# A change to a kernel

A Trainium2 kernel in raw Bass. Each change is traced through the code before it is run; then its result is given, and at the end why.

## The inputs

From the reference program:

~~~python
kernel_name = 'mk_cond_resid_d2_seqx_r4_99b236'
~~~

The reference program's inputs, by name, type and shape:

~~~text
x: float32 [32, 64, 1024]
itok_B_2_6: int32 [32]
condB_codebook: float32 [32]
L0_cond_W_gate: float32 [2752, 1024]
L0_cond_W_up: float32 [2752, 1024]
L0_cond_W_down: float32 [1024, 2752]
L0_cond_A_gate: float32 [1, 16, 16, 1024]
L0_cond_B_gate: float32 [1, 16, 2752, 16]
L0_cond_A_up: float32 [1, 16, 16, 1024]
L0_cond_B_up: float32 [1, 16, 2752, 16]
L0_cond_A_down: float32 [1, 16, 16, 2752]
L0_cond_B_down: float32 [1, 16, 1024, 16]
L1_cond_weight: float32 [1024, 1024]
L1_cond_scale_log: float32 [1024, 8, 1]
L1_cond_lora_A: float32 [64, 1024]
L1_cond_lora_B: float32 [1024, 64]
~~~

## The kernel

This version passes the check below. Parts that the changes do not touch are left out, as marked.

~~~python
import concourse.bass as bass
from concourse import mybir
from contextlib import ExitStack
F32 = mybir.dt.float32
F32R = mybir.dt.float32r
I32 = mybir.dt.int32
U8 = mybir.dt.uint8
ALU = mybir.AluOpType
ACT = mybir.ActivationFunctionType
AX = mybir.AxisListType
P = 128
BATCH, SEQ, H = 32, 64, 1024
F = 2752
RANK, NADAPT = 16, 16
LRANK = 64
NCODE = 32
TG = 512
NG = BATCH * SEQ // TG
BG = TG // SEQ
NPAIR = BG // 2
KT = H // P
NT = F // P
FREST = F - NT * P
FT = NT + 1
FC = 3
HT = H // P
HALF_TG = TG // 2
UNIT = KT * P
U_G0, U_UP0, U_A, U_P = 0, 1, 2, 2
U_M = U_P + 2 * NT
MORE_LOADS = BG // 2 - 1
U_AD = U_M + 1
U_D = U_AD + FC
U_FFN = U_D + FC * HT
SLOTS = 4
LN_B = FT + HT
PIECES = [(256 * i, 256) for i in range(5)] + [(1280, 384), (1664, 384)]
QCOLS = sum(w for _, w in PIECES)
QW = max(w for _, w in PIECES)
NQ = len(PIECES) * NG
assert QCOLS * NG == KT * H and U_FFN % SLOTS == 0
NPIECE = len(PIECES)
BUFFERS = 2
MID = NCODE // 2
QSTEPS = 5 + 2 * (NCODE - 1) + 4
EXP_STEPS = 27
HALF = float(0.5)
LOG2E = 1.4426950408889634
LN2_HI, LN2_LO = 0.693359375, -2.12194440e-4
EXP_POLY = [1.9875691500e-4, 1.3981999507e-3, 8.3334519073e-3, 4.1665795894e-2, 1.6666665459e-1,
            5.0000001201e-1]
ROUND = 12582912.0
def build(nc, x_in, idx_in, code_in, w_in, agu_in, bgu_in, ad_in, bd_in, qw_in, slog_in, qa_in, qb_in,
          mask_gu_in, out):
    ctx = ExitStack()
    with ctx:
        def sb(name, shape, dt=F32):
            return ctx.enter_context(nc.sbuf_tensor(name, shape, dt))
        def sem(name):
            return ctx.enter_context(nc.semaphore(name))
        def dram(name, shape):
            return nc.dram_tensor(name, shape, F32, kind="Internal").ap()
        agu_g = dram("agu_gathered", [NG, 2, P, 2, 4, KT * RANK])
        bgu_g = dram("bgu_gathered", [NG, FT, 2 * RANK, NPAIR, 2 * P])
# ... lines 65 to 90 left out
        q_b, q_b_first = q_out, t_masked[:, 0:PIECES[0][1]]
# ... lines 92 to 103 left out
        def f32(ap):
            return ap.bitcast(F32)
        FIRST_PARTS = (slice(0, 2), slice(2, 4), slice(4, 6), slice(6, KT))
        e_all = x1[:, :, :].rearrange("p a n -> p (a n)").rearrange("p (b n) -> p b n", n=KT * H // P)
        e_scale, e_recip, sn, sr, sp_, s1, s2 = (e_all[:, i, :] for i in range(7))
        sx = e_scale
        def bank(name):
            return ctx.enter_context(nc.psum_tensor(name, [P, TG], F32))
        gate_ps = [bank("gate_ps0"), bank("gate_ps1")]
        up_ps = [bank("up_ps0"), bank("up_ps1")]
        t_ps = bank("t_ps")
        out_ps = [bank("out_ps0"), bank("out_ps1")]
        code_ps = bank("code_ps")[:, 0:NCODE]
        idx_loaded, code_loaded, masks_loaded = sem("idx_loaded"), sem("code_loaded"), sem("masks_loaded")
        slog_loaded, scale_stored = sem("slog_loaded"), sem("scale_stored")
        a_gathered, b_gathered, d_gathered = sem("a_gathered"), sem("b_gathered"), sem("d_gathered")
        w_loaded = [sem("w_loaded0"), sem("w_loaded1")]
        x_loaded = [sem("x_loaded0"), sem("x_loaded1")]
        b_first_loaded = sem("b_first_loaded")
        b_loaded, q_loaded, q_ab_loaded = sem("b_loaded"), sem("q_loaded"), sem("q_ab_loaded")
        q_scale_loaded = sem("q_scale_loaded")
        q_ab_rounded, q_ab_split = sem("q_ab_rounded"), sem("q_ab_split")
        x_first_loaded = [sem(f"x_first_loaded{i}") for i in range(len(FIRST_PARTS))]
        x1_loaded = sem("x1_loaded")
        exp_step = sem("exp_step")
        w_rounded, w_split = sem("w_rounded"), sem("w_split")
        x_rounded, x_split = sem("x_rounded"), sem("x_split")
        b_rounded, b_split = sem("b_rounded"), sem("b_split")
        silu_done, act_rounded = sem("silu_done"), sem("act_rounded")
        prod_done, act_split, evac_done = sem("prod_done"), sem("act_split"), sem("evac_done")
        t_masked_s, t_rounded_s, t_rest_s = sem("t_masked_s"), sem("t_rounded_s"), sem("t_rest_s")
        t_summed = sem("t_summed")
        t_hi_placed, t_lo_placed = sem("t_hi_placed"), sem("t_lo_placed")
        xsum_done = sem("xsum_done")
        x1_stored, x1_free = sem("x1_stored"), sem("x1_free")
        out_stored = [sem("out_stored0"), sem("out_stored1")]
# ... lines 140 to 143 left out
        setup_step, idx_ready, scale_ready = sem("setup_step"), sem("idx_ready"), sem("scale_ready")
        def by_tile(w, slot):
            return w[:, slot, :].rearrange("p (k c) -> p k c", k=KT)
        def is_ad(at):
            return U_AD <= at < U_D
        NARROW = P // 2
        def ad_parts(c):
            raw = raw_by_tile(c, False)
            for h, w in enumerate((w_hi, w_lo)):
                tiles = by_tile(w, c % SLOTS)
                yield tiles[:, :, 0:NARROW], tiles[:, :, NARROW:P], raw[:, :, h * NARROW:(h + 1) * NARROW]
        def raw_by_tile(c, last):
            raw, at = w_raw[:, c % 2, :], c if last else c % U_FFN
            if U_A <= at < U_A + 2 or is_ad(at):
                return raw.rearrange("p (c k) -> p k c", k=KT)
            return raw.rearrange("p (k c) -> p k c", k=KT)
        def loop(engine, end):
            return nc.Fori(0, end, engines=[engine.engine], hint_back_edge=True)
        block = ctx.enter_context(nc.Block())
        @block.sync
        def _(sp):
            def wait(semaphore, value):
                sp.wait_ge(semaphore, value)
                sp.nop(nofuse=True)
            def load_unit(c, half, src):
                if half is not None:
                    wait(w_split, half * 2 + (c - 1))
                sp.dma_start(w_raw[:, c % 2, :], src).then_inc(w_loaded[c % 2], 16)
            def a_gu(g, s):
                return agu_g[bass.ds(g, 1), s, :, :, :, :].rearrange("a p m b n -> (a p) (m b n)")
            def a_d(g, s):
                return ad_g[bass.ds(g, 1), s, :, :, :].rearrange("a p b n -> (a p) (b n)")
            def w_eff(o):
                return weff_d[:, :, o * P:(o + 1) * P]
            def load_x(m, j, src):
                wait(x_split, m - 1)
                sp.dma_start(x_raw[:, j % 2, :], src[:, j, :]).then_inc(x_loaded[j % 2], 16)
            def load_b(n, src, width):
                wait(b_split, n + 1)
                for c in range(3):
                    sp.dma_start(b_raw[32 * c:32 * c + 32, :, 0:width], src).then_inc(b_loaded, 16)
            def adapter(g, b):
                return bass.ds(sp.value_load(idx[0:1, bass.ds(g * BG + b, 1)], min_val=0, max_val=NADAPT - 1), 1)
            def gather_a(g, s, b, one):
                sp.dma_start(agu_g[bass.ds(g, 1), bass.ds(s, 1), :, :, b, :].rearrange("a s p m n -> (a s p) m n"),
                             agu_in[one, :, :, :].rearrange("a p m n -> (a p) m n")).then_inc(a_gathered, 16)
            def gather_b(g, s, b, one):
                rows, pair = slice(b % 2 * RANK, b % 2 * RANK + RANK), bass.ds(s * 2 + b // 2, 1)
                sp.dma_start(bgu_g[bass.ds(g, 1), :, rows, pair, :].rearrange("a t k c n -> (a t) (k c) n"),
                             bgu_in[one, :, :, :].rearrange("a t k n -> (a t) k n")).then_inc(b_gathered, 16)
            def gather_d(g, s, b, one):
                rows, pair = slice(b % 2 * RANK, b % 2 * RANK + RANK), bass.ds(s * 2 + b // 2, 1)
                sp.dma_start(ad_g[bass.ds(g, 1), :, :, bass.ds(s * 4 + b, 1), :].rearrange("a t p b n -> (a t) p (b n)"),
                             ad_in[one, :, :, :].rearrange("a t p n -> (a t) p n")).then_inc(d_gathered, 16)
                sp.dma_start(bd_g[bass.ds(g, 1), :, rows, pair, :].rearrange("a t k c n -> (a t) (k c) n"),
                             bd_in[one, :, :, :].rearrange("a t k n -> (a t) k n")).then_inc(d_gathered, 16)
            sp.dma_start(idx_raw[:, :], idx_in).then_inc(idx_loaded, 16)
            load_unit(U_G0, None, w_in[0, :, :])
            for part, loaded in zip(FIRST_PARTS, x_first_loaded):
                sp.dma_start(x_staged[:, part, :], x_in[0, :, part, :]).then_inc(loaded, 16)
            load_unit(U_UP0, None, w_in[1, :, :])
            wait(idx_ready, 1)
            first = [adapter(0, b) for b in range(BG)]
            def load_a_first(s):
                c = U_A + s
                raw = w_raw[:, c % 2, :].rearrange("p (m b n) -> p m b n", m=2, b=BG // 2)
                wait(w_split, c - 1)
                for b in range(BG // 2):
                    sp.dma_start(raw[:, :, b, :],
                                 agu_in[first[s * (BG // 2) + b], :, :, :].rearrange("a p m n -> (a p) m n")).then_inc(w_loaded[c % 2], 16)
            load_a_first(0)
            for b in range(BG):
                rows = slice(b % 2 * RANK, b % 2 * RANK + RANK)
                sp.dma_start(b_raw[rows, b // 2, :],
                             bgu_in[first[b], 0, :, :].rearrange("a r n -> (a r) n")).then_inc(b_first_loaded, 16)
            load_a_first(1)
            load_unit(4, 0, w_in[4 - U_P, :, :])
            wait(b_first_loaded, 16 * BG)
            for c in range(1, 3):
                sp.dma_start(b_raw[32 * c:32 * c + 32, :, :], b_raw[0:32, :, :]).then_inc(b_loaded, 16)
            for b in range(BG):
                if b == BG // 2:
                    load_unit(5, 0, w_in[5 - U_P, :, :])
                gather_b(0, b // 4, b % 4, first[b])
            def b_source(g, n):
                if n < FT:
                    return bgu_g[bass.ds(g, 1), n, :, :, :].rearrange("a r c n -> (a r) c n")
                return bd_g[bass.ds(g, 1), n - FT, :, :, :].rearrange("a r c n -> (a r) c n")
            def ffn(g, last):
                half = g * (U_FFN // 2)
                def before(c):
                    if 7 <= c <= 5 + 2 * NT and c % 2 == 1:
                        q = (c - 5) // 2
                        load_b(g * LN_B + q, b_source(g, q), 2 * P)
                    if 52 <= c <= 73 and (c - 52) % 3 == 0:
                        n = FT + (c - 52) // 3
                        load_b(g * LN_B + n, b_source(g, n), P)
                    if 50 <= c <= 71 and (c - 50) % 3 == 0:
                        j = (c - 50) // 3
                        if last:
                            if j == 0:
                                wait(x1_stored, 16 * HT)
                            load_x((g + 1) * KT + j, j, x1_d[0, :, :, :])
                        else:
                            load_x((g + 1) * KT + j, j, x_in[bass.ds(g + 1, 1), :, :, :].rearrange("a p k n -> (a p) k n"))
                def unit(c):
                    before(c)
                    if U_AD <= c < U_D:
                        load_unit(c, half, a_d(g, c - U_AD))
                    elif c < U_D:
                        load_unit(c, half, w_in[c - U_P, :, :])
                    elif c < U_FFN:
                        load_unit(c, half, w_in[c - U_P - FC, :, :])
                    elif last:
                        load_unit(c, half, w_eff(c - U_FFN))
                    elif c < U_FFN + U_A:
                        load_unit(c, half, w_in[c - U_FFN, :, :])
                    elif c < U_FFN + SLOTS:
                        load_unit(c, half, a_gu(g + 1, c - U_FFN - U_A))
                    else:
                        load_unit(c, half, w_in[c - U_FFN - U_P, :, :])
                wait(b_gathered, (g + 1) * (16 * BG))
                with loop(sp, 2) as i:
                    for k in range(16):
                        if k % 4 == 0:
                            gather_d(g, i, k // 4, adapter(g, i * 4 + k // 4))
                        if k % 4 == 2 and not last:
                            one = adapter(g + 1, i * 4 + k // 4)
                            gather_a(g + 1, i, k // 4, one)
                            gather_b(g + 1, i, k // 4, one)
                        if k % 2 == 1:
                            q = i * 8 + (k + 1) // 2
                            load_b(g * LN_B + q,
                                   bgu_g[bass.ds(g, 1), bass.ds(q, 1), :, :, :].rearrange("a t r c n -> (a t r) c n"), 2 * P)
                        load_unit(6 + k, half + i * 8,
                                  w_in[bass.ds(i * 16 + (6 + k - U_P), 1), :, :].rearrange("a p n -> (a p) n"))
                wait(d_gathered, (g + 1) * (2 * 16 * BG))
                for c in range(38, U_FFN):
                    unit(c)
                if not last:
                    wait(a_gathered, (g + 1) * (16 * BG))
                for c in range(U_FFN, U_FFN + SLOTS):
                    if last:
                        wait_w_eff(c - U_FFN)
                    unit(c)
                if not last:
                    wait(b_gathered, (g + 2) * (16 * BG))
                    load_b((g + 1) * LN_B, b_source(g + 1, 0), 2 * P)
                    unit(U_FFN + 4)
                    unit(U_FFN + 5)
            def wait_w_eff(o):
                after = sum(at % H >= (o + 1) * P for at, _ in PIECES[-2:])
                wait(weff_stored, 16 * (NQ - after))
            def second(g, last):
                half = NG * (U_FFN // 2) + g * (HT // 2)
                def store(o, cols=slice(0, TG), extra=0, stored=None):
                    wait(evac_done, (NG + g) * HT + (o + 1 + BUFFERS + extra))
                    sp.dma_start(out[bass.ds(g, 1), o, :, cols].rearrange("a p n -> (a p) n"),
                                 x1[:, o % 2, cols]).then_inc(stored or out_stored[o % 2], 16)
                def load(c):
                    if c < HT:
                        wait_w_eff(c)
                    load_unit(c, half, w_eff(c % HT))
                load(SLOTS)
                load(SLOTS + 1)
                if not last:
                    wait(x1_stored, (g + 2) * (16 * HT))
                    wait(weff_stored, 16 * NQ)
                    wait(x_split, (g + NG + 1) * KT)
                    sp.dma_start(x_staged, x1_d[bass.ds(g + 1, 1), :, :, :].rearrange("a p k n -> (a p) k n")).then_inc(x1_loaded, 16)
                for o in range(HT):
                    if last and o == HT - 1:
# ... lines 316 to 334 left out
        def _(pool):
            def wait(semaphore, value):
                pool.wait_ge(semaphore, value)
                pool.nop(nofuse=True)
            def load_adapter(g, i, raw=q_b):
                at, width = PIECES[i]
                for rows in (slice(0, LRANK), slice(LRANK, 2 * LRANK)):
                    pool.dma_start(q_a[rows, :], qa_in[:, bass.ds(g * 8 + at // 256, 1), :].rearrange("r a n -> r (a n)")).then_inc(q_ab_loaded, 16)
                    pool.dma_start(raw[rows, 0:width], qb_in[:, at:at + width]).then_inc(q_ab_loaded, 16)
            pool.sem_inc(x1_free, BUFFERS)
            pool.sem_inc(piece_stored, 1)
            pool.dma_start(e_scale, slog_in).then_inc(slog_loaded, 16)
            pool.dma_start(code[:, :], code_in[0:1, :].to_broadcast([P, NCODE])).then_inc(code_loaded, 16)
            load_adapter(0, 0, q_b_first)
# ... lines 349 to 377 left out
            for n, make in enumerate(chain):
                if n:
                    pool.wait_ge(exp_step, n)
                make().then_inc(exp_step, 1)
            wait(scale_ready, 1)
            pool.dma_start(scale_d[0, :, :], e_scale).then_inc(scale_stored, 16)
            pool.dma_start(scale_d[1, :, :], e_recip).then_inc(scale_stored, 16)
            wait(scale_stored, 32)
            scale_row = scale_d.rearrange("a p n -> a (p n)")
            weff_flat = weff_d.rearrange("p k n -> p (k n)")
            def row(g, i, r):
                at, width = PIECES[i]
                return scale_row[r:r + 1, bass.ds(g * QCOLS + at, width)].to_broadcast([P, width])
            def load_piece(g, i):
                at, width = PIECES[i]
                pool.dma_start(q_w[:, 0:width], qw_in[:, bass.ds(g * QCOLS + at, width)]).then_inc(q_loaded, 16)
                pool.dma_start(q_recip[:, 0:width], row(g, i, 1)).then_inc(q_loaded, 16)
            def load_scale(g, i):
                pool.dma_start(q_scale[:, 0:PIECES[i][1]], row(g, i, 0)).then_inc(q_scale_loaded, 16)
            def store_x1(n, j, dst):
                wait(evac_done, n + 1 + BUFFERS)
                pool.dma_start(dst, x1[:, j % 2, :]).then_inc(x1_stored, 16)
                wait(x1_stored, n * 16 + 16)
                pool.sem_inc(x1_free, 1)
            def fetch_after(g, last, i):
                n = g * NPIECE + i
                if i + 1 < NPIECE or not last:
                    after = (g, i + 1) if i + 1 < NPIECE else (g + 1, 0)
                    wait(delta_done, n + 1)
                    load_adapter(*after)
                    wait(q_step, n * QSTEPS + (3 + QSTEPS))
                    load_piece(*after)
            def finish(g, last, i):
                n, (at, width) = g * NPIECE + i, PIECES[i]
                wait(q_step, n * QSTEPS + 2 * QSTEPS)
                if i + 1 < NPIECE:
                    load_scale(g, i + 1)
                elif not last:
                    load_scale(g + 1, 0)
                pool.dma_start(weff_flat[:, bass.ds(g * QCOLS + at, width)], q_out[:, 0:width]).then_inc(weff_stored, 16)
                wait(weff_stored, n * 16 + 16)
                pool.sem_inc(piece_stored, 1)
            def ffn(g, last):
                for i in range(5):
                    fetch_after(g, last, i)
                    finish(g, last, i)
                for i in range(5, NPIECE):
                    fetch_after(g, last, i)
                    for j in range((i - 5) * 4, (i - 5) * 4 + 4):
                        store_x1(g * HT + j, j, x1_d[bass.ds(g, 1), :, j, :].rearrange("a p n -> (a p) n"))
                    finish(g, last, i)
# ... lines 429 to 435 left out
        def _(act):
            def copy(dst, src):
                return nc.scalar.activation(dst, src, ACT.Copy)
            def round_unit(c, half, last=False):
                act.wait_ge(w_loaded[c % 2], 16 * (half + (c // 2 + 1 + MORE_LOADS)))
                if is_ad(c):
                    for hi, _, raw in ad_parts(c):
                        done = copy(hi, raw)
                else:
                    done = copy(by_tile(w_hi, c % SLOTS), raw_by_tile(c, last))
                done.then_inc(w_rounded, 1)
            def round_x1(g, j):
                act.wait_ge(evac_done, (NG * HT + g * HT) + (j + 1 + BUFFERS))
                copy(x_hi[:, j, :], x_staged[:, j, :]).then_inc(x_rounded, 1)
            def round_b(n, width):
                act.wait_ge(b_loaded, 16 * (3 * n + 2))
                copy(b_stack[:, :, 0:width], b_raw[:, :, 0:width]).then_inc(b_rounded, 1)
            def round_ab(n, width, raw=q_b):
                act.wait_ge(q_ab_loaded, n * 64 + 64)
                copy(qa_stack[:, :], q_a[:, :]).then_inc(q_ab_rounded, 1)
                copy(qb_hi[:, 0:width], raw[:, 0:width]).then_inc(q_ab_rounded, 1)
            def place_t(n, rows_in, sets, dst):
                act.wait_ge(t_masked_s, n + 1)
                copy(t_rounded[0:rows_in, :], t_masked[0:rows_in, :]).then_inc(t_rounded_s, 1)
                act.wait_ge(t_rounded_s, n + 1)
                parts = [(c, m, p) for c in range(2) for m in range(sets) for p in range(2)]
                for c, m, p in parts:
                    rows = slice(32 * (2 * m + p), 32 * (2 * m + p) + 32)
                    source = t_rounded[rows, :].rearrange("r (s p n) -> r s p n", s=2, p=2)[:, :, p, :]
                    last = copy(dst(slice(32 * c, 32 * c + 32), m, p), f32(source))
                last.then_inc(t_hi_placed, 1)
            def gu_dst(rows, m, p):
                return t_gu[rows, m, :, :].rearrange("r (s p) n -> r s p n", s=2)[:, :, p, :]
            def d_dst(rows, m, p):
                return t_d[rows, :, :].rearrange("r (s p) n -> r s p n", s=2)[:, :, p, :]
            def silu_pair(q, k):
                act.wait_ge(act_split, q + 1)
                nc.scalar.activation(gated[:, k % 2, :], gate_ps[k % 2][:, :], ACT.Silu).then_inc(silu_done, 1)
            def round_act(q, k, dst):
                act.wait_ge(prod_done, q + 1 + BUFFERS)
                copy(dst, gated[:, k % 2:k % 2 + 1, :]).then_inc(act_rounded, 1)
            act.wait_ge(w_loaded[0], 16)
            copy(w_hi[:, U_G0, :], w_raw[:, U_G0, :]).then_inc(w_rounded, 1)
            for part, loaded in zip(FIRST_PARTS, x_first_loaded):
                act.wait_ge(loaded, 16)
                for j in range(part.start, part.stop):
                    copy(x_hi[:, j, :], x_staged[:, j, :]).then_inc(x_rounded, 1)
            act.wait_ge(w_loaded[1], 16)
            copy(w_hi[:, U_UP0, :], w_raw[:, U_UP0, :]).then_inc(w_rounded, 1)
            for c in range(U_A, SLOTS):
                round_unit(c, 0)
            round_ab(0, PIECES[0][1], q_b_first)
            def ffn(g, last):
                base, half = g * U_FFN, g * (U_FFN // 2)
                def done(v):
                    act.wait_ge(unit_done, base + (v + 1))
                def paired(q):
                    act.wait_ge(lora_done, g * FT + q + 1)
                done(U_G0)
                round_unit(4, half)
                round_b(g * LN_B, 2 * P)
                done(U_UP0)
                round_unit(5, half)
                done(U_A + 1)
                place_t(2 * g, P, 2, gu_dst)
                round_unit(6, half)
                round_unit(7, half)
                paired(0)
                round_b(g * LN_B + 1, 2 * P)
                silu_pair(g * FT, 0)
                round_act(g * FT, 0, act_hi[:, 0:1, :])
                def pairs(i, at):
                    for k in range(8):
                        act.wait_ge(unit_done, base + i * 8 + (5 + k))
                        round_unit(8 + at * 8 + k, half + (i - at) * 4)
                        if k % 2 == 1:
                            q = i * 4 + (1 + k // 2)
                            paired(q)
                            silu_pair(g * FT + q, 1 + k // 2)
                            round_b(g * LN_B + q + 1, 2 * P)
                            round_act(g * FT + q, 1 + k // 2, act_hi[:, bass.ds(q, 1), :])
                        if k == 4:
                            round_ab(g * NPIECE + i + 1, PIECES[at + 1][1])
                with loop(act, 4) as i:
                    pairs(i, 0)
                pairs(4, 4)
                done(44)
                round_unit(48, half)
                paired(NT)
                act.wait_ge(act_split, g * FT + NT + 1)
                nc.scalar.activation(gated[FREST:P, 1, :], gate_ps[1][0:FREST, :], ACT.Silu).then_inc(silu_done, 1)
                act.wait_ge(prod_done, g * FT + FT + BUFFERS)
                copy(act_hi[0:FREST, NT, :], gated[0:FREST, 1, :]).then_inc(act_rounded, 1)
                for v in (45, 46):
                    done(v)
                    round_unit(v + 4, half)
                done(47)
                place_t(2 * g + 1, NARROW, 1, d_dst)
                round_unit(51, half)
                for it in range(2):
                    for k in range(12):
                        if k % 3 == 2:
                            j = it * 4 + k // 3
                            act.wait_ge(x_loaded[(k // 3) % 2], 16 * (g * 4 + it * 2 + (k // 3 // 2 + 1)))
                            act.wait_ge(xsum_done, g * HT + (j + 1))
                            copy(x_hi[:, slice(j, j + 1), :], x_raw[:, (k // 3) % 2:(k // 3) % 2 + 1, :]).then_inc(x_rounded, 1)
                        act.wait_ge(unit_done, base + it * 12 + (U_D + 1 + k))
                        if k % 3 == 0:
                            round_b(g * LN_B + it * 4 + (FT + k // 3), P)
                        round_unit(52 + it * 12 + k, half, last)
                        if k == 7 and not (last and it):
                            round_ab(g * NPIECE + it + 6, PIECES[(it + 6) % NPIECE][1])
# ... lines 548 to 567 left out
        def _(dve):
            def step(n, ins):
                ins.then_inc(setup_step, 1)
                dve.wait_ge(setup_step, n)
# ... lines 572 to 582 left out
            def split_unit(c, u, last=False):
                dve.wait_ge(w_rounded, u + 1)
                if is_ad(c):
                    for hi, lo, raw in ad_parts(c):
                        done = nc.vector.tensor_tensor(lo, raw, f32(hi), ALU.subtract)
                else:
                    done = nc.vector.tensor_tensor(by_tile(w_lo, c % SLOTS), raw_by_tile(c, last),
                                                   f32(by_tile(w_hi, c % SLOTS)), ALU.subtract)
                done.then_inc(w_split, 1)
            def split_x(m, j, at, staged=False):
                dve.wait_ge(x_rounded, m + 1)
                src = x_staged[:, j:j + 1, :] if staged else x_raw[:, j % 2:j % 2 + 1, :]
                nc.vector.tensor_tensor(x_lo[:, at, :], src, f32(x_hi[:, at, :]),
                                        ALU.subtract).then_inc(x_split, 1)
            def split_ab(n, width, raw=q_b):
                under = slice(LRANK, 2 * LRANK)
                dve.wait_ge(q_ab_rounded, n * 2 + 2)
                nc.vector.tensor_tensor(qa_stack[under, :], q_a[under, :], f32(qa_stack[under, :]),
                                        ALU.subtract).then_inc(q_ab_split, 1)
                nc.vector.tensor_tensor(qb_lo[:, 0:width], raw[:, 0:width], f32(qb_hi[:, 0:width]),
                                        ALU.subtract).then_inc(q_ab_split, 1)
            def split_b(n, width):
                rows = slice(2 * RANK, 4 * RANK)
                dve.wait_ge(b_rounded, n + 1)
                nc.vector.tensor_tensor(b_stack[rows, :, 0:width], b_raw[rows, :, 0:width],
                                        f32(b_stack[rows, :, 0:width]), ALU.subtract).then_inc(b_split, 1)
# ... lines 609 to 627 left out
            chain.append(lambda: nc.vector.tensor_copy(code_ps, code[:, :]))
            def codebook(part):
                for n in range(part.start, part.stop):
                    step(4 + n + 1, chain[n]())
            for j in range(KT):
                split_x(j, j, slice(j, j + 1), staged=True)
                if j == KT // 2 - 1:
                    dve.wait_ge(code_loaded, 16)
                    codebook(range(0, 6))
            split_unit(U_UP0, U_UP0)
            codebook(range(6, 9))
            split_unit(U_A, U_A)
            codebook(range(9, len(chain)))
            split_unit(U_A + 1, U_A + 1)
            dve.wait_ge(unit_done, U_G0 + 1)
            split_unit(4, 4)
            split_ab(0, PIECES[0][1], q_b_first)
            split_b(0, 2 * P)
            dve.wait_ge(exp_step, EXP_STEPS)
            nc.vector.reciprocal(e_recip, e_scale).then_inc(scale_ready, 1)
            def piece_steps(n, width):
                delta, w, acc = q_delta[:, 0:width], q_value[:, 0:width], q_acc[:, 0:width]
                steps = []
                def add(make, after=None, before=None):
                    at = len(steps)
                    need = at if after is None else after
                    def run():
                        if before:
                            before()
                        if need > 0 or at == 0:
                            dve.wait_ge(q_step, n * QSTEPS + (need + QSTEPS))
                        make().then_inc(q_step, 1)
                    steps.append(run)
                def inputs():
                    dve.wait_ge(q_loaded, n * 32 + 32)
                    dve.wait_ge(delta_done, n + 1)
                add(lambda: nc.vector.tensor_scalar(delta, t_ps[:, 0:width], HALF, None, ALU.mult), before=inputs)
                add(lambda: nc.vector.tensor_tensor(w, q_w[:, 0:width], delta, ALU.add))
                add(lambda: nc.vector.tensor_tensor(w, w, q_recip[:, 0:width], ALU.mult))
                add(lambda: nc.vector.tensor_copy(q_acc2[:, 0:width], code[:, MID:MID + 1].to_broadcast([P, width])),
                    after=0)
                add(lambda: nc.vector.tensor_copy(acc, code[:, 0:1].to_broadcast([P, width])), after=0)
                chains = ((acc, 0), (q_acc2[:, 0:width], MID))
                def above(chain, i, after):
                    first = chains[chain][1]
                    add(lambda: nc.vector.tensor_scalar(q_mask[:, 2 * (i % 3) + chain, 0:width], w,
                                                        thr[:, first + i + 1:first + i + 2], None, ALU.is_gt), after=after)
                def take(chain, i, before=None):
                    target, first = chains[chain]
                    code_of = code_ps[:, first + i + 1:first + i + 2]
                    add(lambda: nc.vector.copy_predicated(target, q_mask[:, 2 * (i % 3) + chain, 0:width],
                                                          code_of.to_broadcast([P, width])), after=0, before=before)
                def settle():
                    at = len(steps)
                    def run():
                        dve.wait_ge(q_step, n * QSTEPS + (at + QSTEPS))
                        dve.nop(nofuse=True)
                    return run
                above(0, 0, len(steps))
                above(1, 0, 0)
                for i in range(MID - 1):
                    if i + 1 < MID - 1:
                        above(0, i + 1, 0)
                        above(1, i + 1, len(steps) - 1)
                        take(0, i)
                    else:
                        take(0, i, settle())
                    take(1, i)
                add(lambda: nc.vector.tensor_scalar(q_mask[:, 2 * ((MID - 1) % 3), 0:width], w,
                                                    thr[:, MID:MID + 1], None, ALU.is_gt))
                add(lambda: nc.vector.copy_predicated(acc, q_mask[:, 2 * ((MID - 1) % 3), 0:width],
                                                      q_acc2[:, 0:width]), after=0, before=settle())
                add(lambda: nc.vector.tensor_tensor(acc, acc, w, ALU.subtract))
                add(lambda: nc.vector.tensor_tensor(acc, acc, w, ALU.add))
                add(lambda: nc.vector.tensor_tensor(acc, acc, q_scale[:, 0:width], ALU.mult),
                    before=lambda: dve.wait_ge(q_scale_loaded, n * 16 + 16))
                add(lambda: nc.vector.tensor_tensor(q_out[:, 0:width], acc, delta, ALU.add),
                    before=lambda: dve.wait_ge(piece_stored, n + 1))
                assert len(steps) == QSTEPS
                return steps
            def share(steps, k, of):
                for run in steps[QSTEPS * k // of:QSTEPS * (k + 1) // of]:
                    run()
            def by_half(ap):
                return ap.rearrange("p (a m n) -> p a m n", a=2, n=SEQ)
            def masks(rows):
                mask = mask_gu[rows, :].rearrange("p (a m n) -> p a m n", a=1, n=1)
                return mask.to_broadcast([rows.stop - rows.start, 2, BG // 2, SEQ])
            def place_t(n, rows_in, sets, dst):
                dve.wait_ge(t_rounded_s, n + 1)
                nc.vector.tensor_tensor(t_masked[rows_in, :], t_masked[rows_in, :], f32(t_rounded[rows_in, :]),
                                        ALU.subtract).then_inc(t_rest_s, 1)
                dve.wait_ge(t_rest_s, n + 1)
                for m in range(sets):
                    for p in range(2):
                        rows = slice(32 * (2 * m + p), 32 * (2 * m + p) + 32)
                        source = t_masked[rows, :].rearrange("r (s p n) -> r s p n", s=2, p=2)[:, :, p, :]
                        last = nc.vector.tensor_copy(dst(m, p), source)
                last.then_inc(t_lo_placed, 1)
            LO = slice(4 * RANK, 6 * RANK)
            def place_gu(g):
                rows = slice(0, P)
                nc.vector.tensor_tensor(by_half(t_masked[rows, :]), by_half(t_ps[rows, :]), masks(rows),
                                        ALU.mult).then_inc(t_masked_s, 1)
                place_t(2 * g, rows, 2, lambda m, p: t_gu[LO, m, :, :].rearrange("r (s p) n -> r s p n", s=2)[:, :, p, :])
            def place_d(g):
                rows, under = slice(0, NARROW), slice(NARROW, P)
                nc.vector.tensor_copy(t_masked[rows, :], t_ps[under, :]).then_inc(t_summed, 1)
                dve.wait_ge(t_summed, 2 * g + 1)
                nc.vector.tensor_tensor(t_masked[rows, :], t_masked[rows, :], t_ps[rows, :], ALU.add).then_inc(t_summed, 1)
                dve.wait_ge(t_summed, 2 * g + 2)
                nc.vector.tensor_tensor(by_half(t_masked[rows, :]), by_half(t_masked[rows, :]), masks(rows),
                                        ALU.mult).then_inc(t_masked_s, 1)
                place_t(2 * g + 1, rows, 1, lambda m, p: t_d[LO, :, :].rearrange("r (s p) n -> r s p n", s=2)[:, :, p, :])
            def product(q, k):
                dve.wait_ge(silu_done, q + 1)
                nc.vector.tensor_tensor(gated[:, k % 2, :], gated[:, k % 2, :], up_ps[k % 2][:, :],
                                        ALU.mult).then_inc(prod_done, 1)
            def split_act(q, k, at):
                dve.wait_ge(act_rounded, q + 1)
                nc.vector.tensor_tensor(act_lo[:, at, :], gated[:, k % 2:k % 2 + 1, :], f32(act_hi[:, at, :]),
                                        ALU.subtract).then_inc(act_split, 1)
            def sum_x(j, at):
                nc.vector.tensor_tensor(x1[:, j % 2:j % 2 + 1, :], f32(x_hi[:, at, :]), f32(x_lo[:, at, :]),
                                        ALU.add).then_inc(xsum_done, 1)
            def residual(n, j, at):
                dve.wait_ge(x1_free, n + 1)
                sum_x(j, at)
            def evacuate(n, j, cols=slice(0, TG), of=None):
                dve.wait_ge(xsum_done, n + 1)
                nc.vector.tensor_tensor(x1[:, j % 2, cols], x1[:, j % 2, cols], (of or out_ps[j % 2])[:, cols],
                                        ALU.add).then_inc(evac_done, 1)
            dve.wait_ge(masks_loaded, 16)
            dve.wait_ge(q_ab_split, 2)
            def ffn(g, last):
                base = g * U_FFN
                def done(v):
                    dve.wait_ge(unit_done, base + (v + 1))
                done(U_A + 1)
                place_gu(g)
                split_unit(5, base + 5)
                split_unit(6, base + 6)
                split_unit(7, base + 7)
                split_b(g * LN_B + 1, 2 * P)
                product(g * FT, 0)
                split_act(g * FT, 0, slice(0, 1))
                def pairs(i, at):
                    steps = piece_steps(g * NPIECE + i, 256)
                    for k in range(8):
                        split_unit(8 + at * 8 + k, base + i * 8 + (8 + k))
                        if k % 2 == 1:
                            q = i * 4 + (1 + k // 2)
                            product(g * FT + q, 1 + k // 2)
                            split_b(g * LN_B + q + 1, 2 * P)
                            split_act(g * FT + q, 1 + k // 2, bass.ds(q, 1))
                        share(steps, k, 8)
                        if k == 4:
                            split_ab(g * NPIECE + i + 1, PIECES[at + 1][1])
                with loop(dve, 4) as i:
                    pairs(i, 0)
                pairs(4, 4)
                split_unit(48, base + 48)
                dve.wait_ge(silu_done, g * FT + 22)
                nc.vector.tensor_tensor(gated[0:FREST, 1, :], gated[FREST:P, 1, :], gate_ps[1][FREST:P, :],
                                        ALU.mult).then_inc(prod_done, 1)
                dve.wait_ge(act_rounded, g * FT + 22)
                nc.vector.tensor_tensor(act_hi[FREST:P, NT, :], gated[0:FREST, 1, :],
                                        f32(act_hi[0:FREST, NT, :]), ALU.subtract).then_inc(act_split, 1)
                for v in (45, 46):
                    done(v)
# ... lines 798 to 851 left out
        def _(pe):
            mm = nc.tensor.matmul
            def three(out_ap, w_hi_ap, w_lo_ap, m_hi, m_lo, start, stop=False):
                mm(out_ap, w_hi_ap, m_hi, start=start, stop=False)
                mm(out_ap, w_hi_ap, m_lo, start=False, stop=False)
                return mm(out_ap, w_lo_ap, m_hi, start=False, stop=stop)
            def unit(slot, out_ap, moving, start=True, stop=False, tiles=KT, wait=None, mark=None):
                for k in range(tiles):
                    if wait:
                        wait(k)
                    m_hi, m_lo = moving(k)
                    n = m_hi.shape[0]
                    cols = slice(k * P, (k + 1) * P)
                    last = three(out_ap, w_hi[0:n, slot, cols], w_lo[0:n, slot, cols], m_hi, m_lo,
                                 start and k == 0, stop and k == tiles - 1)
                    if mark:
                        mark(k, last)
                return last
            def stacked(out_ap, slot, k, stop=False):
                cols = slice(k * P, (k + 1) * P)
                mm(out_ap, w_hi[:, slot, cols], act_hi[:, NT, :], start=False, stop=False)
                return mm(out_ap, w_lo[:, slot, cols], act_hi[:, NT, :], start=False, stop=stop)
            def x_moving(k):
                return x_hi[:, k, :], x_lo[:, k, :]
            def lora(out_tile, b_ap, t_ap, stop=True):
                for pair in range(NPAIR):
                    last = mm(out_tile[:, pair * P:(pair + 1) * P], b_ap[:, pair, :], t_ap[:, pair, :],
                              start=False, stop=stop and pair == NPAIR - 1)
                return last
            def delta(n, width, read):
                pe.wait_ge(t_masked_s, read)
                pe.wait_ge(q_ab_split, n * 2 + 2)
                pe.wait_ge(q_step, n * QSTEPS + 1)
                mm(t_ps[:, 0:width], qa_stack[:, :], qb_hi[:, 0:width], start=True, stop=False)
                mm(t_ps[:, 0:width], qa_stack[:, :], qb_lo[:, 0:width], start=False, stop=True).then_inc(delta_done, 1)
            def gate(base, c, q, k):
                pe.wait_ge(w_split, base + c + 1)
                pe.wait_ge(prod_done, q + 1)
                unit(c % SLOTS, gate_ps[k % 2][:, :], x_moving).then_inc(unit_done, 1)
            def up(base, c, k):
                pe.wait_ge(w_split, base + c + 1)
                unit(c % SLOTS, up_ps[k % 2][:, :], x_moving).then_inc(unit_done, 1)
            def lora_pair(k, n_b):
                pe.wait_ge(b_split, n_b + 2)
                lora(gate_ps[k % 2], b_stack[:, :, 0:P], t_gu[:, 0, :, :])
                lora(up_ps[k % 2], b_stack[:, :, P:2 * P], t_gu[:, 1, :, :]).then_inc(lora_done, 1)
            def ffn(g):
# ... lines 899 to 904 left out
                for s in range(2):
                    pe.wait_ge(w_split, base + (U_A + s + 1))
                    cols = slice(s * TG // 2, (s + 1) * TG // 2)
                    for k in range(KT):
# ... lines 909 to 916 left out
                with loop(pe, 5) as i:
                    for k in range(8):
# ... lines 919 to 924 left out
                        else:
                            gate(base + i * 8, 5 + k, g * FT + q + 1, 2 + k // 2)
                pe.wait_ge(b_split, g * LN_B + FT + 1)
                lora(gate_ps[1], b_stack[:, :, 0:P], t_gu[:, 0, :, :], stop=False)
                lora(gate_ps[1], b_stack[:, :, P:2 * P], t_gu[:, 1, :, :]).then_inc(lora_done, 1)
                def act_moving(t):
                    return act_hi[:, t, :], act_lo[:, t, :]
# ... lines 932 to 944 left out
                with loop(pe, 2) as it:
                    for k in range(12):
# ... lines 947 to 955 left out
                        if s == 2:
                            last = stacked(out_ps[jj % 2][:, :], c % SLOTS, NT - s * KT)
                            if k == 2:
                                pe.wait_ge(t_hi_placed, 2 * g + 2)
                                pe.wait_ge(t_lo_placed, 2 * g + 2)
                            pe.wait_ge(b_split, g * LN_B + it * 4 + (FT + jj + 2))
                            last = lora(out_ps[jj % 2], b_stack[:, :, 0:P], t_d[:, :, :])
                        last.then_inc(unit_done, 1)
                        if k == 1:
                            delta(g * NPIECE + it + 5, PIECES[5][1], 2 * g + 2)
            def second(g, last):
                base = NG * U_FFN + g * HT
                for o in range(HT):
                    pe.wait_ge(w_split, base + o + 1)
                    pe.wait_ge(evac_done, g * HT + (NG * HT + o + 1))
                    def wait(k):
                        pe.wait_ge(x_split, NG * KT + g * KT + (k + 1))
                    def mark(k, last):
                        if k < KT - 1:
                            last.then_inc(x_used, 1)
# ... lines 976 to 980 left out
                    else:
                        unit(o % SLOTS, out_ps[o % 2][:, :], x_moving, stop=True, wait=wait if o == 0 else None,
                             mark=mark if o == HT - 1 else None).then_inc(unit_done, 1)
            with loop(pe, NG) as g:
# ... lines 985 to 988 left out
def kernel(**inputs):
# ... lines 990 to 992 left out
    def tiles(w, n_k, n_m):
        return w.reshape(n_m, -1, n_k, P).transpose(0, 3, 2, 1)
    def padded(a, axis, size):
        shape = list(a.shape)
        shape[axis] = size - shape[axis]
        return np.concatenate([a, np.zeros(shape, a.dtype)], axis)
# ... lines 999 to 1003 left out
    FP = FC * KT * P
    gate, up = tiles(w_gate[:whole], KT, NT), tiles(w_up[:whole], KT, NT)
    rest = tiles(np.concatenate([w_gate[whole:], w_up[whole:]]), KT, 1)
    def rest_twice(a):
        return np.concatenate([a, a[..., whole:]], -1)
# ... lines 1009 to 1022 left out
    rows, cols = np.arange(P)[:, None], np.arange(BG)[None, :]
# ... lines 1024 to 1040 left out
    aps = {n: nc.dram_tensor(n, a.shape, mybir.dt.from_np(a.dtype), kind="ExternalInput").ap()
           for n, a in arrays.items()}
    out = nc.dram_tensor("out", [NG, HT, P, TG], F32, kind="ExternalOutput").ap()
# ... lines 1044 to 1047 left out
~~~

## The check

Each version is built for the chip and then run in the instruction-level simulator with its race detector on. The run must end, and the outputs must be finite and agree with the reference within bounds. A version can fail by a data race, a semaphore race, a deadlock, NaN or inf, wrong values, a read of memory that it has not written, or a refusal by the build. The simulator fills memory that was never written with NaN and refuses most reads of bytes that still belong to an earlier tile.

## Change 1, to the kernel above

~~~diff
--- before.py
+++ after.py
@@ -25,6 +25,7 @@
 FC = 3
 HT = H // P
 HALF_TG = TG // 2
+EARLY = 4
 UNIT = KT * P
 U_G0, U_UP0, U_A, U_P = 0, 1, 2, 2
 U_M = U_P + 2 * NT
@@ -119,7 +120,7 @@
         a_gathered, b_gathered, d_gathered = sem("a_gathered"), sem("b_gathered"), sem("d_gathered")
         w_loaded = [sem("w_loaded0"), sem("w_loaded1")]
         x_loaded = [sem("x_loaded0"), sem("x_loaded1")]
-        b_first_loaded = sem("b_first_loaded")
+        b_first_loaded, b_early_gathered = sem("b_first_loaded"), sem("b_early_gathered")
         b_loaded, q_loaded, q_ab_loaded = sem("b_loaded"), sem("q_loaded"), sem("q_ab_loaded")
         q_scale_loaded = sem("q_scale_loaded")
         q_ab_rounded, q_ab_split = sem("q_ab_rounded"), sem("q_ab_split")
@@ -187,10 +188,10 @@
             def gather_a(g, s, b, one):
                 sp.dma_start(agu_g[bass.ds(g, 1), bass.ds(s, 1), :, :, b, :].rearrange("a s p m n -> (a s p) m n"),
                              agu_in[one, :, :, :].rearrange("a p m n -> (a p) m n")).then_inc(a_gathered, 16)
-            def gather_b(g, s, b, one):
+            def gather_b(g, s, b, one, part=slice(0, FT), gathered=b_gathered):
                 rows, pair = slice(b % 2 * RANK, b % 2 * RANK + RANK), bass.ds(s * 2 + b // 2, 1)
-                sp.dma_start(bgu_g[bass.ds(g, 1), :, rows, pair, :].rearrange("a t k c n -> (a t) (k c) n"),
-                             bgu_in[one, :, :, :].rearrange("a t k n -> (a t) k n")).then_inc(b_gathered, 16)
+                sp.dma_start(bgu_g[bass.ds(g, 1), part, rows, pair, :].rearrange("a t k c n -> (a t) (k c) n"),
+                             bgu_in[one, part, :, :].rearrange("a t k n -> (a t) k n")).then_inc(gathered, 16)
             def gather_d(g, s, b, one):
                 rows, pair = slice(b % 2 * RANK, b % 2 * RANK + RANK), bass.ds(s * 2 + b // 2, 1)
                 sp.dma_start(ad_g[bass.ds(g, 1), :, :, bass.ds(s * 4 + b, 1), :].rearrange("a t p b n -> (a t) p (b n)"),
@@ -222,18 +223,22 @@
             for c in range(1, 3):
                 sp.dma_start(b_raw[32 * c:32 * c + 32, :, :], b_raw[0:32, :, :]).then_inc(b_loaded, 16)
             for b in range(BG):
-                if b == BG // 2:
-                    load_unit(5, 0, w_in[5 - U_P, :, :])
-                gather_b(0, b // 4, b % 4, first[b])
+                gather_b(0, b // 4, b % 4, first[b], slice(1, EARLY), b_early_gathered)
+            load_unit(5, 0, w_in[5 - U_P, :, :])
             def b_source(g, n):
                 if n < FT:
                     return bgu_g[bass.ds(g, 1), n, :, :, :].rearrange("a r c n -> (a r) c n")
                 return bd_g[bass.ds(g, 1), n - FT, :, :, :].rearrange("a r c n -> (a r) c n")
+            wait(b_early_gathered, 16 * BG)
+            load_b(1, b_source(0, 1), 2 * P)
+            load_unit(6, 0, w_in[6 - U_P, :, :])
+            for b in range(BG):
+                gather_b(0, b // 4, b % 4, first[b], slice(EARLY, FT))
             def ffn(g, last):
                 half = g * (U_FFN // 2)
                 def before(c):
-                    if 7 <= c <= 5 + 2 * NT and c % 2 == 1:
-                        q = (c - 5) // 2
+                    if 40 <= c <= 4 + 2 * NT and c % 2 == 0:
+                        q = (c - 4) // 2
                         load_b(g * LN_B + q, b_source(g, q), 2 * P)
                     if 52 <= c <= 73 and (c - 52) % 3 == 0:
                         n = FT + (c - 52) // 3
@@ -262,7 +267,6 @@
                         load_unit(c, half, a_gu(g + 1, c - U_FFN - U_A))
                     else:
                         load_unit(c, half, w_in[c - U_FFN - U_P, :, :])
-                wait(b_gathered, (g + 1) * (16 * BG))
                 with loop(sp, 2) as i:
                     for k in range(16):
                         if k % 4 == 0:
@@ -272,13 +276,15 @@
                             gather_a(g + 1, i, k // 4, one)
                             gather_b(g + 1, i, k // 4, one)
                         if k % 2 == 1:
-                            q = i * 8 + (k + 1) // 2
+                            q = i * 8 + (k + 3) // 2
+                            if k == 1:
+                                wait(b_gathered, (g + 1) * (16 * BG))
                             load_b(g * LN_B + q,
                                    bgu_g[bass.ds(g, 1), bass.ds(q, 1), :, :, :].rearrange("a t r c n -> (a t r) c n"), 2 * P)
-                        load_unit(6 + k, half + i * 8,
-                                  w_in[bass.ds(i * 16 + (6 + k - U_P), 1), :, :].rearrange("a p n -> (a p) n"))
+                        load_unit(7 + k, half + i * 8,
+                                  w_in[bass.ds(i * 16 + (7 + k - U_P), 1), :, :].rearrange("a p n -> (a p) n"))
                 wait(d_gathered, (g + 1) * (2 * 16 * BG))
-                for c in range(38, U_FFN):
+                for c in range(39, U_FFN):
                     unit(c)
                 if not last:
                     wait(a_gathered, (g + 1) * (16 * BG))
@@ -291,6 +297,8 @@
                     load_b((g + 1) * LN_B, b_source(g + 1, 0), 2 * P)
                     unit(U_FFN + 4)
                     unit(U_FFN + 5)
+                    load_b((g + 1) * LN_B + 1, b_source(g + 1, 1), 2 * P)
+                    unit(U_FFN + 6)
             def wait_w_eff(o):
                 after = sum(at % H >= (o + 1) * P for at, _ in PIECES[-2:])
                 wait(weff_stored, 16 * (NQ - after))
@@ -482,9 +490,9 @@
                     copy(x_hi[:, j, :], x_staged[:, j, :]).then_inc(x_rounded, 1)
             act.wait_ge(w_loaded[1], 16)
             copy(w_hi[:, U_UP0, :], w_raw[:, U_UP0, :]).then_inc(w_rounded, 1)
-            for c in range(U_A, SLOTS):
-                round_unit(c, 0)
+            round_unit(U_A, 0)
             round_ab(0, PIECES[0][1], q_b_first)
+            round_unit(U_A + 1, 0)
             def ffn(g, last):
                 base, half = g * U_FFN, g * (U_FFN // 2)
                 def done(v):
@@ -494,10 +502,9 @@
                 done(U_G0)
                 round_unit(4, half)
                 round_b(g * LN_B, 2 * P)
-                done(U_UP0)
-                round_unit(5, half)
                 done(U_A + 1)
                 place_t(2 * g, P, 2, gu_dst)
+                round_unit(5, half)
                 round_unit(6, half)
                 round_unit(7, half)
                 paired(0)
@@ -511,8 +518,8 @@
                         if k % 2 == 1:
                             q = i * 4 + (1 + k // 2)
                             paired(q)
+                            round_b(g * LN_B + q + 1, 2 * P)
                             silu_pair(g * FT + q, 1 + k // 2)
-                            round_b(g * LN_B + q + 1, 2 * P)
                             round_act(g * FT + q, 1 + k // 2, act_hi[:, bass.ds(q, 1), :])
                         if k == 4:
                             round_ab(g * NPIECE + i + 1, PIECES[at + 1][1])
@@ -638,13 +645,13 @@
             codebook(range(6, 9))
             split_unit(U_A, U_A)
             codebook(range(9, len(chain)))
+            split_ab(0, PIECES[0][1], q_b_first)
+            dve.wait_ge(exp_step, EXP_STEPS)
+            nc.vector.reciprocal(e_recip, e_scale).then_inc(scale_ready, 1)
             split_unit(U_A + 1, U_A + 1)
             dve.wait_ge(unit_done, U_G0 + 1)
             split_unit(4, 4)
-            split_ab(0, PIECES[0][1], q_b_first)
             split_b(0, 2 * P)
-            dve.wait_ge(exp_step, EXP_STEPS)
-            nc.vector.reciprocal(e_recip, e_scale).then_inc(scale_ready, 1)
             def piece_steps(n, width):
                 delta, w, acc = q_delta[:, 0:width], q_value[:, 0:width], q_acc[:, 0:width]
                 steps = []
@@ -777,8 +784,8 @@
                         split_unit(8 + at * 8 + k, base + i * 8 + (8 + k))
                         if k % 2 == 1:
                             q = i * 4 + (1 + k // 2)
+                            split_b(g * LN_B + q + 1, 2 * P)
                             product(g * FT + q, 1 + k // 2)
-                            split_b(g * LN_B + q + 1, 2 * P)
                             split_act(g * FT + q, 1 + k // 2, bass.ds(q, 1))
                         share(steps, k, 8)
                         if k == 4:
~~~

### Trace

1. Hunks in order.
 - `EARLY = 4`, and a new semaphore `b_early_gathered`.
 - `gather_b` gains `part` and `gathered`.
 - SP setup: an early gather of tiles 1..3, then unit 5, a wait, `load_b(1)`, unit 6, and the gather of tiles 4..21.
 - `before`: the condition moves to even c from 40 (`b_raw`).
 - SP `ffn`: the first wait is dropped and a wait appears at `k == 1`; q shifts by one, and loop units become 7+k.
 - SP tail: `load_b` of tile 1 and `unit(U_FFN + 6)` for the next group.
 - ACT: `round_ab(0)` goes before unit 3, `round_unit(5)` goes after `place_t` with `done(U_UP0)` removed, and `round_b` goes before `silu_pair`.
 - DVE: `split_ab(0)` and the reciprocal go before unit 3, and `split_b` goes before `product`.

2. Constants: NT=21, FT=22, U_M=44, U_AD=45, U_D=48, U_FFN=72, LN_B=30, BG=8, NG=4.

3. Is the partial slice legal in `gather_b`? The destination `"a t k c n -> (a t) (k c) n"` now has t of 3 or 18 out of 22, so a and t do not join by stride. However, a has size 1. The passing `gather_a` merges `(a s p)` with a and s both of size 1 over a sliced s, the same kind of merge. Source and destination have equal t counts. The access is DRAM to DRAM on SP, which the DMA path allows.

4. Who writes each `bgu_g` tile before its read? For g=0, tile 0 goes straight to `b_raw` through `b_first_loaded`. Tiles 1..3 come under `b_early_gathered`: 8 DMAs of 16 make 128, and `wait(b_early_gathered, 16 * BG)` precedes `load_b(1, ...)`. Tiles 4..21 come under `b_gathered`, again 128. The first loop read is tile 2, after `wait(b_gathered, (g + 1) * (16 * BG))` at k=1. The Trainium skill (DMA page) says that the full increment means the data has landed; every wait here takes the full total. Closed.

5. Does the repeated wait at i=1 race? At i=0 the wait passes at 128 before any `gather_b(g + 1)` is issued (k=2). At i=1 increments towards 256 may be in flight, but the same engine has already seen 128, so they cannot satisfy the wait in place of missing ones. For g≥1 the tail's `(g + 2)` wait already reached the total. This closes on SP's own program order.

6. Which tiles and units does SP load? Loop q = i*8+(k+3)//2 gives 2..9 and then 10..17. `before` gives c=40→18 up to c=46→21. With tile 1 loaded ahead, 1..21 come exactly once. Units: i=0 7..22, i=1 23..38, then `range(39, U_FFN)`; units 4, 5 and 6 precede. The wait for loop unit 7+k is base+16i+6+k, which is c−1, so unit c−2 is split and its raw slot is free. The weight index is c−2, correct.

7. `b_raw` and `b_loaded`: `round_b(n)` waits 16*(3n+2). The setup copies give 32 for n=0, and `load_b(1)` makes 80, which n=1 needs. `load_b(1)` waits `b_split` 2. PE waits n_b+2 for tile n_b, so the count runs one ahead, and 2 means `split_b(0)` is done, with `round_b(0)` and the two SBUF copies before it. Nothing overwrites `b_raw` early.

8. Does setup hang? SP's unit 5 needs unit 3 split, now behind `split_ab(0)` and `exp_step`. `round_ab(0)` needs only Pool's adapter load. The printed exp loop increments its own steps on Pool; its chain contents are left out, but the printed code shows no link from them to unit 3. `load_b(1)` then needs `split_b(0)`: unit 4 is already loaded, unit 0 is already split, and `b_loaded` 32 comes from copies already issued. Unit 6 needs unit 4 split. No cycle is visible.

9. Does the start of the body hang? ACT now runs `place_t` before rounding unit 5. DVE runs `place_gu` before `split_unit(5)`, so it does not ask for unit 5 first. `done(U_A + 1)` covers units 1, 2 and 3, so w_hi slots 1, 2 and 3 are free for units 5, 6 and 7 and the dropped `done(U_UP0)` is implied. At k=1 SP stalls in `load_b(2)` until `split_b(1)`, which follows units 5..7 on DVE; unit 7 was issued at k=0. `round_b(1)` needs `paired(0)`. The PE lines around that first lora are partly left out, but gate unit 6 reuses gate bank 0 and waits for product 0, so that lora cannot need unit 6 or later. Closed.

10. Middle trip, tile Q: SP issues `load_b(Q)` before unit 2Q+4, when unit 2Q+3 is already issued. It waits for `split_b(Q-1)`, which DVE reaches after `split_unit` 2Q+3. ACT rounds Q−1 after unit 2Q+3 and `paired(Q-2)`. For Q=10 that is units up to 23, with load_b(10) before unit 24 (i=1, k=1). Last, Q=21: unit 45 is issued, then load_b, then unit 46; ACT rounds tile 21 after unit 47, and `split_b(21)` follows DVE's unit 47. Tile 22 loads at c=52, after it. The supply always stays ahead.

11. Do the reorderings race on `b_stack` or PSUM? `round_b(q+1)` still follows `paired(q)`, so lora q has finished reading `b_stack`. `split_b` waits `b_rounded`. An earlier lora q+1 writes the banks of parity (q+1)%2 while silu and product q read parity q%2. Bank reuse is still held by gate's `prod_done` wait. `silu_pair(q)` now follows `round_b(q+1)`, whose load needs only `split_b(q)`; DVE issues that before `product(q-1)`. No wait points back.

12. Group tail: `load_b` n=31 for g=0 waits 32, the next group's `split_b(0)`, whose DVE line for g>0 lies in a left-out part. The ACT side, `round_unit(4)` and `round_b`, needs unit 76 and load_b(30), both already issued. `unit(78)` calls `before(78)`, where no range matches, and takes w_in[4], the same row as unit 6; its wait is 77, next unit 4 split. Nothing earlier needs unit 78. The last group skips this tail, as it should.

13. Moved DVE instructions: the neighbours of `split_ab(0)` and the reciprocal touch other buffers. `reciprocal(e_recip, e_scale)` keeps its `exp_step` wait, and `split_ab` keeps `q_ab_rounded`. `q_b_first` in `t_masked` is consumed before `place_gu`, held by `dve.wait_ge(q_ab_split, 2)`.

14. Forecast: no fault is found. The riskiest new access is the loop's `load_b`, now one unit earlier and able to stall SP; `wait(b_split, n + 1)` against DVE's order closes it. The remaining doubt is the left-out tail of DVE's `ffn`. A pass is expected.

Verdict before the run: it passes the check (chance of passing: 86 in 100).

### Result

The version passed the check. It also gave the right result on a Trainium2 chip.

## Why change 1 passed

A near version failed with a semaphore race:

~~~text
SemaphoreRace: SP (I-564) waits for semaphore $106 b_gathered >= 128, which can be met by SP (I-281) (incremented it to 16), SP (I-286) (incremented it to 32), SP (I-291) (incremented it to 48), SP (I-296) (incremented it to 64), SP (I-301) (incremented it to 80), SP (I-306) (incremented it to 96), SP (I-311) (incremented it to 112), SP (I-316) (incremented it to 128) and also by SP (I-286) (incremented it to 32), SP (I-291) (incremented it to 48), SP (I-296) (incremented it to 64), SP (I-301) (incremented it to 80), SP (I-306) (incremented it to 96), SP (I-311) (incremented it to 112), SP (I-316) (incremented it to 128), SP (I-473) (incremented it to 144): on hardware the wait may pass afte [cut]
~~~

From that version to this one:

~~~diff
--- before.py
+++ after.py
@@ -238,6 +238,6 @@
                 half = g * (U_FFN // 2)
                 def before(c):
-                    if 39 <= c <= 3 + 2 * NT and c % 2 == 1:
-                        q = (c - 3) // 2
+                    if 40 <= c <= 4 + 2 * NT and c % 2 == 0:
+                        q = (c - 4) // 2
                         load_b(g * LN_B + q, b_source(g, q), 2 * P)
                     if 52 <= c <= 73 and (c - 52) % 3 == 0:
@@ -278,5 +278,5 @@
                         if k % 2 == 1:
                             q = i * 8 + (k + 3) // 2
-                            if (k + 3) // 2 == EARLY:
+                            if k == 1:
                                 wait(b_gathered, (g + 1) * (16 * BG))
                             load_b(g * LN_B + q,
~~~

The change is easiest to break where `b_gathered` serves two groups: SP waits for one group's total while the next group's gathers increment the same semaphore. Here `if k == 1:` guards `wait(b_gathered, (g + 1) * (16 * BG))`. For g=0 at i=0 it waits for 128 before `k % 4 == 2` first issues `gather_b(g + 1, ...)`. The wait at i=1 repeats a total SP has already seen, so the new gathers cannot stand in for missing ones.

The near version tested `(k + 3) // 2 == EARLY`, which first holds at k=5, after the gather at k=2. Its message names that overlap: I-564 waits for 128, and I-473, which takes the count to 144, can replace I-281. The deciding rule comes from the message and the Trainium skill's DMA page: with two DMAs in flight on one semaphore, a later DMA's early completions can fill the count.

The other line holds by one unit. `load_b(Q)` needs `split_b(Q-1)`, which DVE reaches after unit 2Q+3; `q = (c - 4) // 2` puts the load before unit 2Q+4. The near version's c=39 gave Q=18 before unit 39, whose split it needed: a hang by the printed code, which the message shown, a semaphore race, does not report.

The trace in hindsight. The forecast was right. Step 5 decided it: it placed the wait at k=1 before the gather at k=2 and closed the repeat at i=1. Step 10 recounts correctly: Q=18 is loaded before unit 40, after unit 39. Steps 8, 9 and 12 rested partly on left-out lines: Pool's chain contents, PE's first lora and DVE's tail. The pass settles those doubts for the simulator, and the chip run gave the right result.

To carry over. When a wait for a DMA total is moved inside a loop that also issues the next group's DMAs on the same semaphore, check that its first pass, or something else that orders the counted increments first, comes before the first such issue. When loads are moved between ordered units, recount which unit's split each load waits for.
